# Two alternating spread buffers for the S4 input layout, with the related waits, the Scalar-queue issue point and the first-region size adjusted

A Trainium2 kernel in raw Bass, reviewed for correctness before it was run.

## The reference

~~~python
import numpy as np
import jax
import jax.numpy as jnp
def _softmax(x, axis=-1):
    return jax.nn.softmax(x, axis=axis)
def _gelu(x):
    return jax.nn.gelu(x, approximate=True)
def _silu(x):
    return jax.nn.silu(x)
def _sigmoid(x):
    return jax.nn.sigmoid(x)
def _layernorm(x, axis=-1, eps=1e-05):
    m = jnp.mean(x, axis=axis, keepdims=True)
    v = jnp.var(x, axis=axis, keepdims=True)
    return (x - m) / jnp.sqrt(v + eps)
def _scatter_add(tgt, idx, src, axis=0):
    return tgt.at[idx].add(src)
def _segment_sum(src, seg, n):
    return jax.ops.segment_sum(src, seg, n)
kernel_name = 'mk_hybrid_d1_jaxref_r4_97bbbd'
def setup_inputs(seed: int=0):
    np.random.seed(seed)
    _w = jnp.asarray
    def _L0_attn_a_setup():
        import jax, jax.numpy as jnp
        import numpy as np
        B, L, D = (2, 512, 256)
        H = 16
        HD = D // H
        WINDOW = 64
        def _window_mask(seq_len, window_size, dtype):
            half = window_size // 2
            i = jnp.arange(seq_len)[:, None]
            j = jnp.arange(seq_len)[None, :]
            allowed = jnp.abs(i - j) <= half
            return jnp.where(allowed, jnp.zeros((), dtype), jnp.asarray(-jnp.inf, dtype))
        key = jax.random.key(seed)
        k1, k2, k3 = jax.random.split(key, 3)
        s = 0.02
        return {'x': jax.random.normal(k1, (B, L, D), dtype=jnp.float32), 'w_qkv': jax.random.normal(k2, (D, 3 * D), dtype=jnp.float32) * s, 'b_qkv': jnp.zeros((3 * D,), dtype=jnp.float32), 'w_out': jax.random.normal(k3, (D, D), dtype=jnp.float32) * s, 'b_out': jnp.zeros((D,), dtype=jnp.float32)}
    _L0_attn_a_in = _L0_attn_a_setup()
    def _L0_attn_b_setup():
        import jax, jax.numpy as jnp
        import numpy as np
        B, L, H, N = (16, 256, 256, 64)
        def _s4_block(x, log_dt, A_real_log, A_imag, C_real, C_imag, D, W_out, b_out):
            Lq = x.shape[1]
            dt = jnp.exp(log_dt)
            A = -jnp.exp(A_real_log) + 1j * A_imag
            C = C_real + 1j * C_imag
            dtA = dt[:, None] * A
            coef = C * (jnp.exp(dtA) - 1.0) / A
            vand = jnp.exp(dtA[:, :, None] * jnp.arange(Lq, dtype=jnp.float32))
            kern = 2.0 * jnp.einsum('hn,hnl->hl', coef, vand).real
            n = 2 * Lq
            k_f = jnp.fft.rfft(kern, n=n)
            u_f = jnp.fft.rfft(x, n=n, axis=1)
            y = jnp.fft.irfft(u_f * k_f.T[None], n=n, axis=1)[:, :Lq, :]
            y = jax.nn.gelu(y + x * D)
            z = y @ W_out + b_out
            a, g = jnp.split(z, 2, axis=-1)
            return a * jax.nn.sigmoid(g)
        key = jax.random.key(seed)
        k = jax.random.split(key, 8)
        x = jax.random.normal(k[0], (B, L, H), dtype=jnp.float32)
        log_dt = np.log(0.001) + jax.random.uniform(k[1], (H,), dtype=jnp.float32) * (np.log(0.1) - np.log(0.001))
        A_real_log = jnp.log(0.5 * jnp.ones((H, N), dtype=jnp.float32))
        A_imag = jnp.pi * jnp.broadcast_to(jnp.arange(N, dtype=jnp.float32), (H, N))
        C_real = jax.random.normal(k[2], (H, N), dtype=jnp.float32) * 0.5 ** 0.5
        C_imag = jax.random.normal(k[3], (H, N), dtype=jnp.float32) * 0.5 ** 0.5
        D = jax.random.normal(k[4], (H,), dtype=jnp.float32)
        W_out = jax.random.normal(k[5], (H, 2 * H), dtype=jnp.float32) / np.sqrt(H)
        b_out = jnp.zeros((2 * H,), dtype=jnp.float32)
        return dict(x=x, log_dt=log_dt, A_real_log=A_real_log, A_imag=A_imag, C_real=C_real, C_imag=C_imag, D=D, W_out=W_out, b_out=b_out)
    _L0_attn_b_in = _L0_attn_b_setup()
    def _L0_ffn_setup():
        import jax, jax.numpy as jnp
        import numpy as np
        BLOCK = 16
        _GRID = jnp.array([0.0, 0.5, 1.0, 1.5, 2.0, 3.0, 4.0, 6.0], dtype=jnp.float32)
        _MID = jnp.array([0.25, 0.75, 1.25, 1.75, 2.5, 3.5, 5.0], dtype=jnp.float32)
        def fp4_quant_dequant(x):
            shape = x.shape
            xb = x.reshape(shape[:-1] + (shape[-1] // BLOCK, BLOCK))
            scale = jnp.max(jnp.abs(xb), axis=-1, keepdims=True) / 6.0
            scale = jnp.maximum(scale, jnp.float32(1e-12))
            xn = xb / scale
            idx = jnp.searchsorted(_MID, jnp.abs(xn))
            q = _GRID[idx] * jnp.sign(xn) * scale
            return q.reshape(shape)
        def fp4_linear(x, w):
            xq = fp4_quant_dequant(x)
            wq = fp4_quant_dequant(w)
            return jnp.einsum('bsk,nk->bsn', xq, wq)
        key = jax.random.key(seed)
        k1, k2, k3, k4 = jax.random.split(key, 4)
        H, I = (256, 704)
        x = jax.random.normal(k1, (4, 1024, H), dtype=jnp.float32)
        w_gate = jax.random.normal(k2, (I, H), dtype=jnp.float32) * 0.02
        w_up = jax.random.normal(k3, (I, H), dtype=jnp.float32) * 0.02
        w_down = jax.random.normal(k4, (H, I), dtype=jnp.float32) * 0.02
        return {'x': x, 'w_gate': w_gate, 'w_up': w_up, 'w_down': w_down}
    _L0_ffn_in = _L0_ffn_setup()
    _d = {'L0_attn_a_x': _L0_attn_a_in['x'], 'L0_attn_a_w_qkv': _L0_attn_a_in['w_qkv'], 'L0_attn_a_b_qkv': _L0_attn_a_in['b_qkv'], 'L0_attn_a_w_out': _L0_attn_a_in['w_out'], 'L0_attn_a_b_out': _L0_attn_a_in['b_out'], 'L0_attn_b_log_dt': _L0_attn_b_in['log_dt'], 'L0_attn_b_A_real_log': _L0_attn_b_in['A_real_log'], 'L0_attn_b_A_imag': _L0_attn_b_in['A_imag'], 'L0_attn_b_C_real': _L0_attn_b_in['C_real'], 'L0_attn_b_C_imag': _L0_attn_b_in['C_imag'], 'L0_attn_b_D': _L0_attn_b_in['D'], 'L0_attn_b_W_out': _L0_attn_b_in['W_out'], 'L0_attn_b_b_out': _L0_attn_b_in['b_out'], 'L0_ffn_w_gate': _L0_ffn_in['w_gate'], 'L0_ffn_w_up': _L0_ffn_in['w_up'], 'L0_ffn_w_down': _L0_ffn_in['w_down']}
    _x0 = _d['L0_attn_a_x']
    _d['L0_attn_a_x'] = jax.random.normal(jax.random.fold_in(jax.random.key(seed), 1), (4, 1024, 256), dtype=_x0.dtype)
    del _x0
    return _d
def reference(L0_attn_a_x, L0_attn_a_w_qkv, L0_attn_a_b_qkv, L0_attn_a_w_out, L0_attn_a_b_out, L0_attn_b_log_dt, L0_attn_b_A_real_log, L0_attn_b_A_imag, L0_attn_b_C_real, L0_attn_b_C_imag, L0_attn_b_D, L0_attn_b_W_out, L0_attn_b_b_out, L0_ffn_w_gate, L0_ffn_w_up, L0_ffn_w_down):
    def _L0_attn_a_ref(x, w_qkv, b_qkv, w_out, b_out):
        import jax, jax.numpy as jnp
        import numpy as np
        B, L, D = (2, 512, 256)
        H = 16
        HD = D // H
        WINDOW = 64
        def _window_mask(seq_len, window_size, dtype):
            half = window_size // 2
            i = jnp.arange(seq_len)[:, None]
            j = jnp.arange(seq_len)[None, :]
            allowed = jnp.abs(i - j) <= half
            return jnp.where(allowed, jnp.zeros((), dtype), jnp.asarray(-jnp.inf, dtype))
        b, l, d = x.shape
        qkv = x @ w_qkv + b_qkv
        qkv = qkv.reshape(b, l, 3, H, HD)
        q = jnp.transpose(qkv[:, :, 0], (0, 2, 1, 3))
        k = jnp.transpose(qkv[:, :, 1], (0, 2, 1, 3))
        v = jnp.transpose(qkv[:, :, 2], (0, 2, 1, 3))
        scale = 1.0 / np.sqrt(HD)
        scores = jnp.einsum('bhqd,bhkd->bhqk', q, k) * scale
        scores = scores + _window_mask(l, WINDOW, scores.dtype)[None, None]
        attn = jax.nn.softmax(scores, axis=-1)
        out = jnp.einsum('bhqk,bhkd->bhqd', attn, v)
        out = jnp.transpose(out, (0, 2, 1, 3)).reshape(b, l, d)
        return out @ w_out + b_out
    def _L0_attn_b_ref(x, log_dt, A_real_log, A_imag, C_real, C_imag, D, W_out, b_out):
        import jax, jax.numpy as jnp
        import numpy as np
        B, L, H, N = (16, 256, 256, 64)
        def _s4_block(x, log_dt, A_real_log, A_imag, C_real, C_imag, D, W_out, b_out):
            Lq = x.shape[1]
            dt = jnp.exp(log_dt)
            A = -jnp.exp(A_real_log) + 1j * A_imag
            C = C_real + 1j * C_imag
            dtA = dt[:, None] * A
            coef = C * (jnp.exp(dtA) - 1.0) / A
            vand = jnp.exp(dtA[:, :, None] * jnp.arange(Lq, dtype=jnp.float32))
            kern = 2.0 * jnp.einsum('hn,hnl->hl', coef, vand).real
            n = 2 * Lq
            k_f = jnp.fft.rfft(kern, n=n)
            u_f = jnp.fft.rfft(x, n=n, axis=1)
            y = jnp.fft.irfft(u_f * k_f.T[None], n=n, axis=1)[:, :Lq, :]
            y = jax.nn.gelu(y + x * D)
            z = y @ W_out + b_out
            a, g = jnp.split(z, 2, axis=-1)
            return a * jax.nn.sigmoid(g)
        return _s4_block(x, log_dt, A_real_log, A_imag, C_real, C_imag, D, W_out, b_out)
    def _L0_ffn_ref(x, w_gate, w_up, w_down):
        import jax, jax.numpy as jnp
        import numpy as np
        BLOCK = 16
        _GRID = jnp.array([0.0, 0.5, 1.0, 1.5, 2.0, 3.0, 4.0, 6.0], dtype=jnp.float32)
        _MID = jnp.array([0.25, 0.75, 1.25, 1.75, 2.5, 3.5, 5.0], dtype=jnp.float32)
        def fp4_quant_dequant(x):
            shape = x.shape
            xb = x.reshape(shape[:-1] + (shape[-1] // BLOCK, BLOCK))
            scale = jnp.max(jnp.abs(xb), axis=-1, keepdims=True) / 6.0
            scale = jnp.maximum(scale, jnp.float32(1e-12))
            xn = xb / scale
            idx = jnp.searchsorted(_MID, jnp.abs(xn))
            q = _GRID[idx] * jnp.sign(xn) * scale
            return q.reshape(shape)
        def fp4_linear(x, w):
            xq = fp4_quant_dequant(x)
            wq = fp4_quant_dequant(w)
            return jnp.einsum('bsk,nk->bsn', xq, wq)
        gate = fp4_linear(x, w_gate)
        y = fp4_linear(x, w_up)
        h = jax.nn.silu(gate) * y
        return fp4_linear(h, w_down)
    x = L0_attn_a_x
    x = x + _L0_attn_a_ref(_layernorm(x, axis=-1), L0_attn_a_w_qkv, L0_attn_a_b_qkv, L0_attn_a_w_out, L0_attn_a_b_out)
    x = x + _L0_ffn_ref(_layernorm(x, axis=-1), L0_ffn_w_gate, L0_ffn_w_up, L0_ffn_w_down)
    x = x + _L0_attn_b_ref(_layernorm(x, axis=-1), L0_attn_b_log_dt, L0_attn_b_A_real_log, L0_attn_b_A_imag, L0_attn_b_C_real, L0_attn_b_C_imag, L0_attn_b_D, L0_attn_b_W_out, L0_attn_b_b_out)
    x = x + _L0_ffn_ref(_layernorm(x, axis=-1), L0_ffn_w_gate, L0_ffn_w_up, L0_ffn_w_down)
    return x
_drawn_inputs = setup_inputs
def setup_inputs(seed=0):
    import zlib
    import numpy as np
    out = dict(_drawn_inputs(seed))
    spreads = {'L0_attn_a_b_qkv': (0.0, 0.1),
     'L0_attn_a_b_out': (0.0, 0.1),
     'L0_attn_b_A_real_log': (-0.6931471824645996, 0.2),
     'L0_attn_b_b_out': (0.0, 0.1)}
    factors = {'L0_attn_a_w_qkv': 3.796}
    for name, (base, spread) in spreads.items():
        noise = np.random.default_rng([zlib.crc32(name.encode()), seed]).standard_normal(out[name].shape)
        drawn = base * np.exp(spread * noise) if base else spread * noise
        out[name] = jnp.asarray(drawn.astype(out[name].dtype))
    for name, factor in factors.items():
        out[name] = (out[name] * factor).astype(out[name].dtype)
    return out
~~~

## The kernel before

This version passed the check below.

Parts that the change does not touch are left out, as marked.

~~~python
from contextlib import ExitStack
import numpy as np
import concourse.bass as bass
from concourse import mybir
F32 = mybir.dt.float32
BF16 = mybir.dt.bfloat16
I32 = mybir.dt.int32
ALU = mybir.AluOpType
ACT = mybir.ActivationFunctionType
AX = mybir.AxisListType
P = 128
BATCH, SEQ, D = 4, 1024, 256
DT = D // P
TPB = SEQ // P
NT = BATCH * TPB
HEADS, HD = 16, 16
HALF_WINDOW = 32
QW = 32
KW = QW + 2 * HALF_WINDOW
WPT = P // QW
QT = 64
KT = QT + 2 * HALF_WINDOW
TPT = P // QT
VC = HD + 1
FIRST_REGION = 48128
FF = 704
FFT = -(-FF // P)
BLOCK = 16
XB, HB = D // BLOCK, FF // BLOCK
WB = HB + XB
WN = FF + D
AHEAD = 4
DOWN = 4
LAY = 9
WSTEPS = NT + AHEAD
WIDE = 512
NARROW = FF - WIDE
WQUADS = 8
VALS, PARTS, TURNS = 4, 2, 3
MODES = 64
CH = 64
CPT = P // CH
SUB = CH // 2
NCHUNK = SEQ // CH
LA, LB = 32, 32
HC = 16
GN = HC * LB
GCH = D // HC
ROW = SEQ + P
TW = SEQ + CH
G, RING, INNER = 2, 8, 6
CPB = 8
QUARTERS = (4, 5, 7)
BY_ACT = (2, 6)
EPS = 1e-5
NEG = -1e30
TWO22 = float(2 ** 22)
CLAMP = 1.5 * TWO22
TIE = 1.0 - 2.0 ** -22
MAGIC = 1.5 * 2 ** 23
TWO_PI = 6.283184
ONES = float(np.array([0x3F803F80], np.uint32).view(np.float32)[0])
B_QKV, B_OUT, B_S4 = 0, 3 * D, 4 * D
LEAD = 7
DENSE = 12
FILL = 3
UNITS = 4 * NT
OVER = 31
RODE = NT + 5 - OVER - AHEAD - 1
HALVES = NT // 4
LAST = NT - 6
class Signals(dict):
    def __init__(self, nc, ctx):
        super().__init__()
        self.nc, self.ctx = nc, ctx
    def __missing__(self, name):
        self[name] = self.ctx.enter_context(self.nc.semaphore(name))
        return self[name]
class Count:
    def __init__(self):
        self.value = 0
    def up(self):
        self.value += 1
        return self.value
def hybrid_block_kernel(nc, a, out):
    pe, act, dve, pool, sp = nc.tensor, nc.scalar, nc.vector, nc.gpsimd, nc.sync
    with ExitStack() as ctx:
        s = Signals(nc, ctx)
        def sb(name, shape, dt, where=ctx):
            return where.enter_context(nc.sbuf_tensor(name, shape, dt))
        def dram(name, shape, dt):
            return nc.dram_tensor(name, shape, dt, kind="Internal").ap()
        banks = ctx.enter_context(nc.psum_tensor("banks", [P, 8, 512], F32))
        x = sb("x", [P, NT, D], F32)
        wgu = sb("w_gate_up", [P, 2, DT, 2, FF], BF16)
        wdn = sb("w_down", [P, 2, FFT, D], BF16)
        wqkv = sb("w_qkv", [P, 2, DT, 3 * D], BF16)
        wout = sb("w_out", [P, 2, DT, D], BF16)
        ws4 = sb("w_s4", [P, 2, DT, 2 * D], BF16)
        bias3 = sb("bias3", [3, 3 * D + D + 2 * D], BF16)
        ones3 = sb("ones3", [3, P], BF16)
        ident = sb("ident", [P, P], F32)
        flip = sb("flip", [P, P], F32)
        identb = sb("identb", [P, P], BF16)
        wmask = sb("wmask", [P, 3, KW], BF16)
        zeros = sb("zeros", [P, HEADS * VC], F32)
        mhalf = sb("mhalf", [P, 1], F32)
        stats = sb("stats", [P, 6, 6], F32)
        mv = sb("mv", [P, 6, 2], F32)
        rstd = sb("rstd", [P, 6, 1], F32)
        nbias = sb("nbias", [P, 6, 1], F32)
        f1_stats = sb("f1_stats", [P, 6], F32)
        f1_mv = sb("f1_mv", [P, NT, 2], F32)
        f1_rstd = sb("f1_rstd", [P, NT], F32)
        f1_nbias = sb("f1_nbias", [P, NT], F32)
        kern_rev = dram("kern_rev", [2, D, ROW], BF16)
        qk_rows = dram("qk_rows", [2, 2, 2, HEADS, HD, SEQ // 2], BF16)
        v_rows = dram("v_rows", [BATCH, SEQ + 2 * HALF_WINDOW, HEADS * VC], F32)
        b_rows = dram("b_rows", [3, 6 * D], BF16)
        xin = a["x"].rearrange("b (t p) d -> p (b t) d", p=P)
        xout = out.rearrange("b (t p) d -> p (b t) d", p=P)
        with ExitStack() as own:
            plain = [sb(f"plain{i}", [P, DT, D], F32, own) for i in range(3)]
            bcol = sb("bias_col", [P, 12], F32, own)
            bpart = sb("bias_part", [P, 3, 12], BF16, own)
            wq_val = sb("wq_val", [P, FF], F32, own)
            wq_mag = sb("wq_mag", [P, FF], F32, own)
            wq_sc = sb("wq_sc", [P, 2 * HB], F32, own)
            pn = sb("s4_parT", [P, 4, D], F32, own)
            ldt = sb("s4_ldt", [P, 2, D], F32, own)
            f, f32, dre, dre32, er, ei = (sb(f"s4s_{k}", [P, D], F32, own)
                                          for k in ("f", "f32", "dre", "dre32", "er", "ei"))
            al, be, th = er, ei, er
            cnt = sb("s4_cnt", [P, LB], F32, own)
            cnti = sb("s4_cnti", [P, LB], I32, own)
            ph = sb("s4_phase", [P, 4], F32, own)
            half_re = sb("s4_half", [P, 2], F32, own)
            drow = sb("s4_drow", [3, HC, LB], BF16, own)
            dvec = sb("s4_d", [3, D], F32, own)
            dsel = sb("s4_dsel", [3, D], BF16, own)
            e31 = sb("s4_e31", [3, LA], BF16, own)
            g_a, g_k, g_cos, g_sin, g_mag, g_P, g_Q = (sb(f"s4b_{k}", [P, GN], F32, own)
                                                       for k in ("a", "k", "cos", "sin", "mag", "P", "Q"))
            kh = [sb(f"s4_kh{i}", [LA, 2, GN], BF16, own) for i in range(2)]
            t1, t2 = g_a[:, 0:D], g_a[:, D:2 * D]
            re, im = g_Q[:, 0:D], g_Q[:, D:2 * D]
            cr, ci = g_P[:, 0:D], g_P[:, D:2 * D]
            par = g_mag[:].rearrange("p (j t a n) -> p j t a n", j=2, t=DT, a=2)
        def ffn_buffers(tag, own):
            return dict(wT=[sb(f"{tag}_wT{i}", [P, 2, WQUADS, P], BF16, own) for i in range(TURNS)],
                        st=[sb(f"{tag}_st{i}", [P, 2, WQUADS * P], BF16, own) for i in range(PARTS)],
                        val=[sb(f"{tag}_val{i}", [P, WN], F32, own) for i in range(VALS)],
                        sc=[sb(f"{tag}_sc{i}", [P, 2, WB], F32, own) for i in range(VALS)])
        with ExitStack() as own:
            ffn1 = ffn_buffers("f1", own)
            sp_xh = [sb(f"sp_xh{i}", [P, 2, D, 2], BF16, own) for i in range(2)]
            spread = sb("spread", [P, CPT, 2, D, 2], BF16, own)
        with ExitStack() as own:
            y = sb("s4_y", [P, NT, D], F32, own)
            yT = [sb(f"s4_yT{i}", [P, 2, DT, P], BF16, own) for i in range(2)]
            sg = [sb(f"s4_sg{i}", [P, D], F32, own) for i in range(2)]
            T_outer = [sb(f"s4_t{i}", [P, G, ROW], BF16, own) for i in range(INNER, RING)]
        sb("first_region", [P, FIRST_REGION], mybir.dt.int8)
        PT = 3
        with ExitStack() as own:
            at_xn = [sb(f"at_xn{i}", [P, D], F32, own) for i in range(2)]
            at_xT = [sb(f"at_xT{i}", [P, 2, DT, P], BF16, own) for i in range(2)]
            qk = sb("qk_hilo", [P, 2, DT, 2, SEQ // 2], BF16, own)
            Q = sb("q_stack", [P, HEADS // 2, SEQ], BF16, own)
            K = sb("k_stack", [P, 2, HEADS // 2, SEQ + 2 * HALF_WINDOW], BF16, own)
            vt = [sb(f"v_tok{i}", [P, HEADS, VC], F32, own) for i in range(2)]
            vw = [sb(f"v_win{i}", [KT, TPT, HEADS * VC], F32, own) for i in range(2)]
            pT = [sb(f"probsT{i}", [KT, 4, P], F32, own) for i in range(PT)]
            mx = sb("rowmax", [P, 2, HEADS], F32, own)
            nmax = sb("neg_max", [P, 2, 2, HEADS], BF16, own)
            nmaxT = sb("neg_maxT", [2 * HEADS, 2, P], BF16, own)
            kmask = sb("kmask", [KT, 3, P], BF16, own)
            rs = sb("rowsum", [P, 2, HEADS], F32, own)
            oh = [sb(f"heads_out{i}", [P, HEADS, HD], F32, own) for i in range(2)]
            oT = [sb(f"heads_outT{i}", [P, 2, DT, P], BF16, own) for i in range(2)]
        with ExitStack() as own:
            X = sb("s4_x", [P, D, CPT, TPB * BATCH, 2], BF16, own)
            T = [sb(f"s4_t{i}", [P, G, ROW], BF16, own) for i in range(INNER)] + T_outer
        with ExitStack() as own:
            ffn2 = ffn_buffers("f2", own)
        ffn = [ffn1, ffn2]
        B_ST, B_AV, B_O, B_X, B_QK, B_G = 2, 3, 4, 5, 6, 7
        B_GATE, B_UP, B_GU, B_Z, B_Y, B_D, B_MAG = 0, 1, 2, 3, 4, 5, 6
        mag = banks[:, B_MAG:B_MAG + 2, :].rearrange("p b n -> p (b n)")
        def doubling(g):
            t = T[g % RING]
            if g % 2:
                return t[0:CH, :, SUB:SUB + TW], t[CH:P, :, 0:TW]
            return t[CH:P, :, 0:TW], t[0:CH, :, SUB:SUB + TW]
        def quartering(g):
            t, p0 = T[g % RING], CH * (g % 2)
            return t[p0 + SUB:p0 + CH, :, 0:TW + SUB], t[p0:p0 + SUB, :, SUB // 2:SUB // 2 + TW + SUB]
        def ring_loaded(g):
            i, n = g % RING, g // RING + 1
            if i not in QUARTERS:
                return s[f"ring{i}"], 32 * n
            if g < INNER:
                return s[f"ring{i}"], 16
            return s[f"pool_ring{i}"], 16 * ((g - INNER) // RING + 1)
        def step_of(c):
            f, k = divmod(c, WSTEPS)
            return f, k, slice(0 if k < NT else D, WN if k >= AHEAD else D)
        def x_step(m):
            return m // NT * WSTEPS + m % NT
        def mask_kind(n):
            t = n % TPB
            return 0 if t == 0 else 2 if t == TPB - 1 else 1
        def matmul3(o, lhs, rhs, start, stop):
            pe.matmul(o, lhs[0], rhs[0], start=start, stop=False)
            pe.matmul(o, lhs[0], rhs[1], start=False, stop=False)
            return pe.matmul(o, lhs[1], rhs[0], start=False, stop=stop)
        def by_tile(bank):
            return bank.rearrange("p (c t) -> p c t", c=DT)
        STEPS = range(-LEAD, NT + 5)
        LAG = 8
# ... lines 221 to 224 left out
        WJOBS = [(r, min(P, FF - r * P)) for r in range(FFT)] + [(r, P) for r in range(DT)]
        WQ_SCALE, WQ_ABS, WQ_ROUND, WQ_TURN, WQ_HIGH, WQ_LOW = 3, 4, 7, (9, 12), (10, 13), (11, 14)
# ... lines 227 to 249 left out
        def sp_program():
            for i in range(8):
                sp.dma_start(x[:, 4 * i:4 * i + 4, :], xin[:, 4 * i:4 * i + 4, :]).then_inc(s[f"x_in{i}"], 16)
                if i == 0:
# ... lines 254 to 258 left out
                    sp.wait_ge(s["b_split"], 1)
                    for src, o, n in ((0, B_QKV, 6), (6, B_OUT, 2), (8, B_S4, 4)):
                        for k in range(3):
                            sp.dma_start(b_rows[k, o:o + P * n].rearrange("(p c) -> p c", c=n), bpart[:, k, src:src + n]
                                         ).then_inc(s["b_out"], 16)
                    sp.dma_start(dvec[:], a["D"].rearrange("(o n) -> o n", o=1).to_broadcast([3, D])).then_inc(s["d_in"], 16)
# ... lines 265 to 281 left out
            for j, name in enumerate(("C_real", "C_imag")):
                for dup in range(2):
                    sp.dma_start(par[:, j, :, dup, :], a[name].rearrange("(t p) n -> p t n", p=P)
                                 ).then_inc(s["par_in"], 16)
            for i, src in ((3, a["w_out"]), (4, a["w_s4"][:, 0:D]), (5, a["w_s4"][:, D:2 * D])):
                sp.wait_ge(s["w_low"], i - 2)
                sp.dma_start(plain[i - 3][:], src.rearrange("(t p) n -> p t n", p=P)).then_inc(s[f"plain_in{i - 3}"], 16)
            for k in STEPS:
                for u in range(4):
                    sp_slot(k, u, 4 * (k + LEAD) + u)
        def sp_slot(k, u, slot):
# ... lines 293 to 311 left out
            if u == 0 and 0 <= p < NT and p % 4 == 3:
# ... lines 313 to 319 left out
                for w in range(2):
                    for even in range(2):
                        for r, v in enumerate(((0, 1, 0), (0, 0, 1))[w]):
                            src = qk_rows[h, w, v].rearrange("(s e) d t -> e d s t", e=2)[even]
                            p0, c0 = 64 * even + 16 * r, h * (SEQ // 2) + w * HALF_WINDOW
                            dst = Q[p0:p0 + 16] if w == 0 else K[p0:p0 + 16, (half // 2) % 2]
                            sp.dma_start(dst[:, :, c0:c0 + SEQ // 2], src).then_inc(s[f"stacked{h}"], 16)
            n = k - 1
            if u == 2 and 0 <= n < NT:
# ... lines 329 to 338 left out
            if u == 3 and 0 <= n < NT:
# ... lines 340 to 344 left out
                if n == 0:
                    sp.wait_ge(s["v_edge"], 16 * 8)
                src = v_rows[b]
                src = bass.AP(tensor=src.tensor, offset=src.offset + t * P * HEADS * VC,
                              ap=[[HEADS * VC, KT], [QT * HEADS * VC, TPT], [1, HEADS * VC]])
                sp.dma_start(vw[n % 2][:], src).then_inc(s[f"v_win{n % 2}"], 16)
            w, j = wq_at(slot + 5)
            if j == 0:
# ... lines 353 to 370 left out
        def pool_program():
# ... lines 372 to 386 left out
            for k in STEPS:
# ... lines 388 to 403 left out
                if k >= OVER:
                    pool_feed(0, k - OVER - AHEAD - 1, step)
            for k in range(RODE, NT + DOWN + 2):
                if k == RODE:
                    pool_f1_rstd(NT // TPB - 1, settle)
                pool_feed(0, k, step)
            pool.wait_ge(s["kern_pad"], 32)
            pool.wait_ge(s["x_laid"], NT // 2)
            for g in range(INNER, D // G):
                if g % 8 in QUARTERS:
# ... lines 414 to 468 left out
        def pool_feed(f, k, step):
# ... lines 470 to 476 left out
            if f == 1 and 0 <= k + AHEAD + 2 < NT:
                m = NT + k + AHEAD + 2
                pool_rstd(m, 2 + m % 2, "f_aggr", "f_rstd", step)
            n = k - DOWN - 1
            if f == 0 and 0 <= n < NT and n % 2:
                pool_pair_rstd(n // 2, step)
# ... lines 483 to 543 left out
                    pool.wait_ge(s["kern_mm"], c)
                pool.tensor_tensor(v3(g_a), by_h(f), by_b, ALU.mult).then_inc(s["gen_a"], 1)
                pool.tensor_tensor(v3(g_P), by_h(f32), by_b, ALU.mult).then_inc(s["gen_p"], 1)
                pool.tensor_tensor(v3(g_mag), by_h(dre), by_b, ALU.mult)
                pool.tensor_tensor(v3(g_k), by_h(dre32), by_b, ALU.mult).then_inc(s["gen_mag"], 1)
            if j == 5:
                pool.wait_ge(s["d_split"], 1)
                pool.tensor_copy(drow[:, :, LB - 1:LB], dsel[:, hs].unsqueeze(2)).then_inc(s["gen_d"], 1)
        def pool_scale(c):
            f, k, cols = step_of(c)
            b, i = ffn[f], c % VALS
            blocks = slice(cols.start // BLOCK, cols.stop // BLOCK)
            nb = blocks.stop - blocks.start
            val = b["val"][i][:, cols].rearrange("p (n k) -> p n k", k=BLOCK)
            pool.wait_ge(s["f_recip"], c + 1)
            pool.tensor_tensor(val, val, b["sc"][i][:, 1, blocks].unsqueeze(2).to_broadcast([P, nb, BLOCK]), ALU.mult
                               ).then_inc(s["f_scaled"], 1)
        def pool_unit(c):
            f, k, cols = step_of(c)
            b, i = ffn[f], c % VALS
            blocks = slice(cols.start // BLOCK, cols.stop // BLOCK)
            nb = blocks.stop - blocks.start
            val = b["val"][i][:, cols].rearrange("p (n k) -> p n k", k=BLOCK)
            pool.wait_ge(s["f_quant"], c + 1)
            pool.tensor_tensor(val, val, b["sc"][i][:, 0, blocks].unsqueeze(2).to_broadcast([P, nb, BLOCK]), ALU.mult
                               ).then_inc(s["f_unit"], 1)
        def act_program():
            for k in STEPS:
                for u in range(4):
                    act_slot(k, u, 4 * (k + LEAD) + u)
                if k >= OVER:
                    act_feed(0, k - OVER - AHEAD - 1)
            for k in range(RODE, NT + LAY):
                act_feed(0, k)
            act_double(2)
            for b in range(D // CPB):
                for g in range(4 * b, 4 * b + 4):
                    act_double(g + 4)
                if b == 0:
                    continue
                act_gelu(b - 1)
            act_gelu(D // CPB - 1)
            for k in range(-AHEAD - 3, NT + 2):
                act_feed(1, k)
        def act_feed(f, k):
            c = f * WSTEPS + k + AHEAD
            if 0 <= k < NT:
                act_silu(f * NT + k)
            if f == 1 and 0 <= k + AHEAD + 3 < NT:
                act_y_high(k + AHEAD + 3)
            if -AHEAD <= k - 2 < NT:
                act_high(c - 2)
            n = k - DOWN - 2
            if f == 0 and 0 <= n < NT and n % 2:
                act_spread(n - 1)
            if -AHEAD <= k - 1 < NT:
                act_abs(c - 1)
            if f == 1 and 0 <= k + AHEAD + 2 < NT:
                act_gate(k + AHEAD + 2)
            if 0 <= k + AHEAD + 1 < NT:
                act_norm(f * NT + k + AHEAD + 1)
            n = k - DOWN - 3
            if f == 0 and LAST <= n < NT and n % 2:
                act.wait_ge(s["sp_low"], n + 1)
                act.wait_ge(s["x_laid"], n // 2)
                spread_half(act, n, 1)
            n = k - DOWN - 2
            if f == 0 and 0 <= n < NT and n % 2:
                act_spread(n)
            if f == 0 and 0 <= k + 1 - LAY < NT and (k + 1 - LAY) % 2:
                act_lay(k + 1 - LAY)
        def act_spread(n):
            act.wait_ge(s["sp_rstd"], n // 2 + 1)
            if n:
                act.wait_ge(s["sp_low"], n)
            xn = banks[:, B_Y, 0:D]
            act.activation(xn, x[:, n, :], ACT.Identity, bias=nbias[:, 4 + n % 2, :], scale=rstd[:, 4 + n % 2, :]
                           ).then_inc(s["sp_norm"], 1)
            act.wait_ge(s["sp_norm"], n + 1)
            if n >= 4 and n % 2 == 0:
                act.wait_ge(s["x_spread"], 64 * (n // 2 - 1))
            act.activation(sp_xh[n // 2 % 2][:, n % 2, :, 1], xn, ACT.Copy).then_inc(s["sp_high"], 1)
        def act_lay(n):
            b, i = divmod(n, TPB)
            act.wait_ge(s["x_spread"], 64 * (n // 2 + 1))
            if n == 1:
                act.wait_ge(s["a_res"], NT)
            words = X[:].rearrange("p d j n v -> p (d j n v)").bitcast(F32)
            words = words.rearrange("p (d j i b) -> p j d i b", d=D, j=CPT, b=BATCH)
            src = spread[:].rearrange("p j t d v -> p (j t d v)").bitcast(F32).rearrange("p (j t d) -> p j d t", j=CPT, t=2)
            for j in range(CPT):
                ins = act.activation(words[:, j, :, i - 1:i + 1, b], src[:, j], ACT.Copy)
            ins.then_inc(s["x_laid"], 1)
        def act_y_high(n):
            act.wait_ge(s["y_turned"], n + 1)
            if n >= 2:
                act.wait_ge(s["z"], n - 1)
            act.activation(yT[n % 2][:, 0], by_tile(banks[:, B_Y, 0:D]), ACT.Copy).then_inc(s["y_high"], 1)
        def act_gate(n):
            act.wait_ge(s["z"], n + 1)
            if n >= 2:
                act.wait_ge(s["gated"], n - 1)
            act.activation(sg[n % 2][:], z_bank(n)[:, D:2 * D], ACT.Tanh, scale=0.5).then_inc(s["sigmoid"], 1)
        def act_slot(k, u, slot):
            U = 4 * k + u
            p = k + LEAD
            if slot in W_SLOTS:
                i = W_SLOTS.index(slot)
                dst, c = WPIECES[i]
                act.wait_ge(s[f"plain_in{i % 3}"], 16 * (i // 3 + 1))
                act.activation(dst[:, 0, :, c:c + D], plain[i % 3][:], ACT.Copy).then_inc(s["w_high"], 1)
            if u == 3 and 0 <= k - 3 < NT:
                n = k - 3
                act.wait_ge(s["o_turned"], n + 1)
                if n >= 2:
                    act.wait_ge(s["out_proj"], n - 1)
                act.activation(oT[n % 2][:, 0], by_tile(banks[:, B_O, 0:D]), ACT.Copy).then_inc(s["o_high"], 1)
            if u == 0 and 0 <= p - 1 < NT:
                n = p - 1
                pos = (n % 4) * P
                act.wait_ge(s["v_proj"], n + 1)
                act.wait_ge(s["v_ones"], 1)
                if n >= 2:
                    act.wait_ge(s[f"v_row{n % 2}"], 16 * (n // 2))
                act.activation(vt[n % 2][:, :, 0:HD], banks[:, B_X, D:2 * D].rearrange("p (h d) -> p h d", h=HEADS),
                               ACT.Copy).then_inc(s["v_copied"], 1)
                act.wait_ge(s["qk_proj"], n + 1)
                if n >= 4:
                    act.wait_ge(s["qk_out"], 128 * (n // 4))
                act.activation(qk[:, :, :, 0, pos:pos + P], banks[:, B_QK, :].rearrange("p (w c t) -> p w c t", w=2, c=DT),
                               ACT.Copy).then_inc(s["qk_high"], 1)
            if u == 2 and p < NT:
                act.wait_ge(s["x_turned"], p + 1)
                if p >= 2:
                    act.wait_ge(s["v_proj"], p - 1)
                act.activation(at_xT[p % 2][:, 0], by_tile(banks[:, B_X, 0:D]), ACT.Copy).then_inc(s["x_high"], 1)
            act_wq(slot)
            if u < 3:
                act_gen(slot)
            V = U - LAG
            if 0 <= V < UNITS:
                act.wait_ge(s["scoresT"], V + 1)
                if V >= PT:
                    act.wait_ge(s["av"], V + 1 - PT)
                act.activation(pT[V % PT][:], banks[:, B_ST, :].rearrange("p (h t) -> p h t", h=4), ACT.Exp,
                               scale=float(HD) ** -0.5).then_inc(s["exp"], 1)
            if u == 3:
                act_gen(slot)
        def act_wq(slot):
            w, j = wq_at(slot)
            if j == WQ_ABS:
# ... lines 695 to 701 left out
            if half is not None:
                act.wait_ge(s["wq_turned"], wq_rounds(w) + half + 1)
                if w == FFT and half == 0:
                    act.wait_ge(s["wdn_zero"], 1)
                for dst, src in wq_copies(w, half, 0):
                    ins = act.activation(dst, src, ACT.Copy)
                ins.then_inc(s["wq_high"], 1)
        def act_gen(slot):
# ... lines 710 to 778 left out
        def dve_program():
# ... lines 780 to 783 left out
            for k in STEPS:
# ... lines 785 to 789 left out
                if k >= OVER:
                    dve_feed1(k - OVER - AHEAD - 1)
            for k in range(RODE, NT + DOWN + 2):
                dve_feed1(k)
            for g in range(4):
# ... lines 795 to 800 left out
            dve_sum(D // CPB - 1)
            for k in range(-AHEAD - 3, NT + DOWN + 1):
                c = WSTEPS + k + AHEAD
                if 0 <= k - DOWN - 1 < NT:
                    dve_resid(NT + k - DOWN - 1)
                n = k + AHEAD + 3
                if 0 <= n < NT:
# ... lines 808 to 828 left out
        def dve_feed1(k):
            c = k + AHEAD
            n = k - DOWN - 1
            if 0 <= n < NT:
                dve_resid(n)
# ... lines 834 to 837 left out
            if -AHEAD <= k < NT:
                dve_scales(c)
            n = k - DOWN - 2
            if 0 <= n < NT and n % 2:
                dve_spread_low(n - 1)
            if -AHEAD <= k - 1 < NT:
                dve_quant(c - 1)
            if 0 <= n < NT and n % 2:
                dve_spread_low(n)
            n = k - DOWN - 1
            if k < NT and 0 <= n < NT:
                dve_stats(n, 4 + n % 2, "sp_aggr", ("f_res", n + 1))
        def dve_spread_low(n):
            dve.wait_ge(s["sp_high"], n + 1)
            high, low = (sp_xh[n // 2 % 2][:, n % 2, :, v] for v in (1, 0))
            dve.tensor_tensor(low, banks[:, B_Y, 0:D], high, ALU.subtract).then_inc(s["sp_low"], 1)
        def dve_stats(n, slot, done, ready):
            if ready:
# ... lines 856 to 863 left out
        def dve_slot(k, u, slot):
            U = 4 * k + u
# ... lines 866 to 950 left out
        def dve_wq(slot):
# ... lines 952 to 982 left out
            if half is not None:
                dve.wait_ge(s["wq_high"], wq_rounds(w) + half + 1)
                for (dst, src), (high, _) in zip(wq_copies(w, half, 1), wq_copies(w, half, 0)):
                    ins = dve.tensor_tensor(dst, src, high, ALU.subtract)
                ins.then_inc(s["wq_low"], 1)
        def dve_gen(slot):
# ... lines 989 to 1023 left out
        def dve_gen_setup():
            def settle(ins):
                ins.then_inc(s["dve_step"], 1)
                dve.wait_ge(s["dve_step"], dve_step.up())
            def exp(dst, src, n):
                k, r, q, i = (t[:, 0:n] for t in (g_k, g_cos, g_sin, g_a))
                i = i.bitcast(I32)
                yield settle(dve.tensor_scalar(r, src, -87.0, 88.0, ALU.max, ALU.min))
                yield settle(dve.tensor_scalar(k, r, float(1 / np.log(2)), MAGIC, ALU.mult, ALU.add))
                yield settle(dve.tensor_scalar(k, k, MAGIC, None, ALU.subtract))
# ... lines 1034 to 1171 left out
        def dve_sum(b):
            src = banks[:, b % 4, :].rearrange("p (c n v) -> p c n v", c=CPB, v=2)
            dst = y[:, :, b * CPB:(b + 1) * CPB].rearrange("p n c -> p c n")
            dve.wait_ge(s["conv"], CPB // G * (b + 1))
            dve.tensor_reduce(dst, src, AX.X, ALU.add).then_inc(s["summed"], 1)
        def pe_program():
            for k in STEPS:
                for u in range(4):
                    pe_slot(k, u, 4 * (k + LEAD) + u)
            for k in range(NT + DOWN):
                if 0 <= k < NT:
                    pe_gate(k)
                    pe_up(k)
                if 0 <= k - DOWN < NT:
                    pe_down(k - DOWN)
            for b in range(D // CPB):
                pe_conv(b)
            for k in range(-AHEAD - 3, NT + DOWN):
                if 0 <= k < NT:
                    pe_gate(NT + k)
# ... lines 1192 to 1197 left out
                if 0 <= k < NT:
                    pe_up(NT + k)
                if 0 <= k - DOWN < NT:
                    pe_down(NT + k - DOWN)
        def pe_z(n):
            o = z_bank(n)
# ... lines 1204 to 1227 left out
        def pe_slot(k, u, slot):
            U = 4 * k + u
# ... lines 1230 to 1461 left out
        def pe_conv(b):
            if b == 0:
                pe.wait_ge(s["x_laid"], NT // 2)
            if b >= 4:
                pe.wait_ge(s["summed"], b - 3)
            for h in range(b * CPB, (b + 1) * CPB):
# ... lines 1468 to 1475 left out
                for w in [0, -1] + list(range(1, NCHUNK - 1)):
                    i0 = max(0, -(-w // 2))
                    u = SEQ - P - CH * w + SUB * (g % 2)
                    ins = pe.matmul(bank[:, 2 * BATCH * i0:2 * NT], T[g % RING][:, h % G, u:u + P],
                                    X[:, h, w % CPT, 0:NT - BATCH * i0, :].rearrange("p n v -> p (n v)"), start=(w == 0), stop=True,
                                    skip_group_check=True)
                if h % G == G - 1:
                    ins.then_inc(s["conv"], 1)
        WPIECES = [(wqkv, 0), (wqkv, D), (wqkv, 2 * D), (wout, 0), (ws4, 0), (ws4, D)]
        W_SLOTS = [0, 1, 2, 8, 10, 12]
        PAR_SLOTS = [1, 6]
        SETUP_PER_SLOT, SETUP_AT, POOL_PER_SLOT = 3, [8, 4, 4, 4], 4
        GEN_SINES = 13
        def sp_rest():
            for c in range(WSTEPS):
                sp_turn(c)
                n = c - AHEAD - DOWN
                if n >= 0:
                    sp_spread(n)
            for n in range(WSTEPS - AHEAD - DOWN, NT):
                sp_spread(n)
            sp.wait_ge(s["x_laid"], NT // 2)
            for g in range(INNER, D // G):
                if g % 8 in (0, 2):
                    for i in range(2):
                        sp.wait_ge(s["conv"], g + i - RING + 1)
                        load_half(g + i, 0)
                    for i in range(2):
                        load_half(g + i, 1)
                elif g % 8 == 6:
                    if g >= RING:
                        sp.wait_ge(s["conv"], g - RING + 1)
                    for v in range(2):
                        load_half(g, v)
            for c in range(WSTEPS, 2 * WSTEPS):
                sp_turn(c)
                n = c - WSTEPS - AHEAD - DOWN
                if n >= 0:
                    sp_store(n)
            for n in range(WSTEPS - AHEAD - DOWN, NT):
                sp_store(n)
            sp.wait_ge(s["stored"], 16 * NT)
        def sp_store(n):
            sp.wait_ge(s["f_res"], NT + n + 1)
            sp.dma_start(xout[:, n, :], x[:, n, :]).then_inc(s["stored"], 16)
        def sp_turn(c):
            f, k, cols = step_of(c)
            b = ffn[f]
            m = f * NT + k - TURNS
            sp.wait_ge(s["f_low"], c + 1)
            if 0 <= k - TURNS < NT:
                sp.wait_ge(s["f_up"], m + 1)
            if k - TURNS >= AHEAD:
                sp.wait_ge(s["f_down"], m - AHEAD + 1)
            sp.dma_start_transpose(b["wT"][c % TURNS][:].rearrange("p v q t -> p (v q) t"),
                                   b["st"][c % PARTS][:].rearrange("p v n -> p (v n)")
                                   ).then_inc(s[f"f_wT{c % PARTS}"], 16)
        def sp_spread(n):
            if n % 2:
                if n == 1:
                    sp.wait_ge(s["a_res"], NT)
                sp.wait_ge(s["sp_low"], n + 1)
                if n >= 3:
                    sp.wait_ge(s["x_laid"], n // 2)
                spread_half(sp, n, 0)
                if n < LAST:
                    spread_half(sp, n, 1)
            if n == 0:
                for i in range(2):
                    sp.wait_ge(s[f"kern_out{i}"], 16 * GCH)
                sp.wait_ge(s["kern_pad"], 32)
            if n < INNER:
                if n in QUARTERS:
                    load_quarter(sp, n)
                else:
                    for v in range(2):
                        load_half(n, v)
        def spread_half(queue, n, j):
            for q in range(CH // SUB):
                r0 = j * CH + q * SUB
                src = sp_xh[n // 2 % 2][r0:r0 + SUB].rearrange("p t d v -> p (t d v)")
                queue.dma_start(spread[q * CH:(q + 1) * CH, j].rearrange("p t d v -> p (t d v)"),
                                src.unsqueeze(1).to_broadcast([SUB, 2, 4 * D])).then_inc(s["x_spread"], 16)
        def load_half(g, v):
            n = (G - 1) * ROW + TW + SUB
            src = bass.AP(tensor=kern_rev.tensor, offset=kern_rev.offset + (v * D + g * G) * ROW, ap=[[1, SUB], [1, n]])
            dst = T[g % RING][CH * (g % 2) + v:CH * (g % 2 + 1):2].rearrange("p c u -> p (c u)")
            sp.dma_start(dst[:, 0:n], src).then_inc(ring_loaded(g)[0], 16)
        def load_quarter(queue, g):
            n = (G - 1) * ROW + TW + SUB + SUB // 2
            src = bass.AP(tensor=kern_rev.tensor, offset=kern_rev.offset + g * G * ROW,
                          ap=[[1, SUB // 2], [D * ROW, 2], [1, n]])
            dst = T[g % RING][CH * (g % 2):CH * (g % 2) + SUB].rearrange("p c u -> p (c u)")
            queue.dma_start(dst[:, 0:n], src).then_inc(ring_loaded(g)[0], 16)
        sp_program()
        sp_rest()
        pool_program()
        act_program()
        dve_program()
        pe_program()
_INS = {"x": "L0_attn_a_x", "w_qkv": "L0_attn_a_w_qkv", "b_qkv": "L0_attn_a_b_qkv", "w_out": "L0_attn_a_w_out",
        "b_out": "L0_attn_a_b_out", "log_dt": "L0_attn_b_log_dt", "A_real_log": "L0_attn_b_A_real_log",
        "A_imag": "L0_attn_b_A_imag", "C_real": "L0_attn_b_C_real", "C_imag": "L0_attn_b_C_imag",
        "D": "L0_attn_b_D", "w_s4": "L0_attn_b_W_out", "b_s4": "L0_attn_b_b_out", "w_gate": "L0_ffn_w_gate",
        "w_up": "L0_ffn_w_up", "w_down": "L0_ffn_w_down"}
def kernel(**inputs):
    import concourse.bacc as bacc
    from concourse.bass_utils import run_bass_kernel_spmd
    nc = bacc.Bacc("TRN2", target_bir_lowering=False, num_devices=1)
    arrays, aps = {}, {}
    for short, name in _INS.items():
        v = np.ascontiguousarray(inputs[name])
        arrays[f"in_{short}"] = v
        aps[short] = nc.dram_tensor(f"in_{short}", v.shape, mybir.dt.from_np(v.dtype), kind="ExternalInput").ap()
    out = nc.dram_tensor("out_x", (BATCH, SEQ, D), F32, kind="ExternalOutput").ap()
    hybrid_block_kernel(nc, aps, out)
    r = run_bass_kernel_spmd(nc, [arrays], core_ids=[0])
    return r.results[0]["out_x"]
~~~

## The change

The change gives the S4 input expansion two `spread` buffers in place of one, chosen by `n // 2 % 2`. The DMAs of one token pair can then start while ScalarE is still laying the previous pair into `X`. The `x_laid` waits are relaxed by one pair to match the second buffer, and the last Scalar-queue halves are issued directly after `act_spread(n)`. `FIRST_REGION` grows so that the reserved region still covers the enlarged group.

~~~diff
--- before.py
+++ after.py
@@ -21,9 +21,9 @@
 QT = 64
 KT = QT + 2 * HALF_WINDOW
 TPT = P // QT
 VC = HD + 1
-FIRST_REGION = 48128
+FIRST_REGION = 50048
 FF = 704
 FFT = -(-FF // P)
 BLOCK = 16
 XB, HB = D // BLOCK, FF // BLOCK
@@ -153,9 +153,9 @@
                         sc=[sb(f"{tag}_sc{i}", [P, 2, WB], F32, own) for i in range(VALS)])
         with ExitStack() as own:
             ffn1 = ffn_buffers("f1", own)
             sp_xh = [sb(f"sp_xh{i}", [P, 2, D, 2], BF16, own) for i in range(2)]
-            spread = sb("spread", [P, CPT, 2, D, 2], BF16, own)
+            spread = [sb(f"spread{i}", [P, CPT, 2, D, 2], BF16, own) for i in range(2)]
         with ExitStack() as own:
             y = sb("s4_y", [P, NT, D], F32, own)
             yT = [sb(f"s4_yT{i}", [P, 2, DT, P], BF16, own) for i in range(2)]
             sg = [sb(f"s4_sg{i}", [P, D], F32, own) for i in range(2)]
@@ -601,16 +601,15 @@
             if f == 1 and 0 <= k + AHEAD + 2 < NT:
                 act_gate(k + AHEAD + 2)
             if 0 <= k + AHEAD + 1 < NT:
                 act_norm(f * NT + k + AHEAD + 1)
-            n = k - DOWN - 3
-            if f == 0 and LAST <= n < NT and n % 2:
-                act.wait_ge(s["sp_low"], n + 1)
-                act.wait_ge(s["x_laid"], n // 2)
-                spread_half(act, n, 1)
             n = k - DOWN - 2
             if f == 0 and 0 <= n < NT and n % 2:
                 act_spread(n)
+                if n >= LAST:
+                    act.wait_ge(s["sp_low"], n + 1)
+                    act.wait_ge(s["x_laid"], n // 2 - 1)
+                    spread_half(act, n, 1)
             if f == 0 and 0 <= k + 1 - LAY < NT and (k + 1 - LAY) % 2:
                 act_lay(k + 1 - LAY)
         def act_spread(n):
             act.wait_ge(s["sp_rstd"], n // 2 + 1)
@@ -629,9 +628,9 @@
             if n == 1:
                 act.wait_ge(s["a_res"], NT)
             words = X[:].rearrange("p d j n v -> p (d j n v)").bitcast(F32)
             words = words.rearrange("p (d j i b) -> p j d i b", d=D, j=CPT, b=BATCH)
-            src = spread[:].rearrange("p j t d v -> p (j t d v)").bitcast(F32).rearrange("p (j t d) -> p j d t", j=CPT, t=2)
+            src = spread[n // 2 % 2][:].rearrange("p j t d v -> p (j t d v)").bitcast(F32).rearrange("p (j t d) -> p j d t", j=CPT, t=2)
             for j in range(CPT):
                 ins = act.activation(words[:, j, :, i - 1:i + 1, b], src[:, j], ACT.Copy)
             ins.then_inc(s["x_laid"], 1)
         def act_y_high(n):
@@ -1534,10 +1533,10 @@
             if n % 2:
                 if n == 1:
                     sp.wait_ge(s["a_res"], NT)
                 sp.wait_ge(s["sp_low"], n + 1)
-                if n >= 3:
-                    sp.wait_ge(s["x_laid"], n // 2)
+                if n >= 5:
+                    sp.wait_ge(s["x_laid"], n // 2 - 1)
                 spread_half(sp, n, 0)
                 if n < LAST:
                     spread_half(sp, n, 1)
             if n == 0:
@@ -1553,9 +1552,9 @@
         def spread_half(queue, n, j):
             for q in range(CH // SUB):
                 r0 = j * CH + q * SUB
                 src = sp_xh[n // 2 % 2][r0:r0 + SUB].rearrange("p t d v -> p (t d v)")
-                queue.dma_start(spread[q * CH:(q + 1) * CH, j].rearrange("p t d v -> p (t d v)"),
+                queue.dma_start(spread[n // 2 % 2][q * CH:(q + 1) * CH, j].rearrange("p t d v -> p (t d v)"),
                                 src.unsqueeze(1).to_broadcast([SUB, 2, 4 * D])).then_inc(s["x_spread"], 16)
         def load_half(g, v):
             n = (G - 1) * ROW + TW + SUB
             src = bass.AP(tensor=kern_rev.tensor, offset=kern_rev.offset + (v * D + g * G) * ROW, ap=[[1, SUB], [1, n]])
~~~

## The check

The check is the build for the chip, then a run in the instruction-level simulator with its race detector on. The run must end, and the outputs must be finite and agree with the reference within bounds. The ways it can end:

A. it passes
B. a data race: two accesses to the same memory (SBUF, PSUM or DRAM) that nothing orders, a PSUM bank conflict among them
C. a semaphore race: a wait that different increments can meet, or an increment or clear that is not ordered with a wait and can change what the wait sees
D. deadlock or hang: instructions wait on each other for ever, whether the build finds the cycle, the simulator stops, or the run times out
E. NaN or inf turns up in an output or on the way
F. wrong values: finite, but they differ from the reference by more than the check allows
G. a read of memory that was never written or still holds another tile's data, or an access out of bounds
H. the build refuses the kernel: no space, an operand or instruction that the hardware rules do not allow, or a check of the builder such as low-precision accumulation
I. the chip stops the program with an error

## The review, before the run

Write m = n // 2 for the pair of an odd n. Each pair issues four DMAs (two halves of two each), all on `s["x_spread"]`, for 64 increments per pair.

**Least trusted: `x_spread`, now shared by two pairs in flight.**
- The consumer `act_lay(n)` waits `act.wait_ge(s["x_spread"], 64 * (n // 2 + 1))`. That count means "pairs 0..m landed" only if pair m+1 cannot increment before the wait is met.
- The old issue guard was `x_laid >= n // 2`. Pair m went out only after pair m-1 was laid, hence after 64·m had been waited for, so one pair's increments were in flight.
- The new guard is `if n >= 5: sp.wait_ge(s["x_laid"], n // 2 - 1)`. Pair m now needs only pairs up to m-2 laid.

First occurrence: at n = 3 SP waits only for `sp_low >= 4`.
- On ScalarE, step k = 9 runs `act_spread(2)`, `act_spread(3)`, then `act_lay(1)`, which waits for `x_spread >= 64`.
- `sp_low` = 4 follows from `act_spread(3)`, before `act_lay(1)` has waited. SP can therefore issue pair 1 while pair 0's 64 increments are still arriving.
- 48 from pair 0 plus 16 from pair 1 meets the wait, and one quarter of `spread[0]` may be unwritten.

No other path orders it.
- The only other `x_spread` wait, `64 * (n // 2 - 1)` in `act_spread`, covers pairs up to m-2. Being on the same semaphore, it is ambiguous too: it protects reuse of `sp_xh[m % 2]` against pair m-2's reads, while pair m-1 may contribute counts.
- Sharing the SP queue does not help. The Trainium skill's DMA page says DMAs on one queue do not complete in order, and that two in flight on one semaphore can satisfy a wait early.
- From n = 27 the Scalar queue issues its half before `act_lay(n - 2)`, so the same program puts later increments ahead of the earlier wait.
- Other double-buffered streams here use a semaphore per slot (`v_win{n % 2}`, `f_wT{c % PARTS}`, `ring{i}`). This one does not.

The simulated time gap between pairs may be long, so values could come out right. An ordering-based detector should still object to the wait.

**Reuse of `spread[m % 2]`.** Its last reader is `act_lay` of pair m-2, and `x_laid >= m - 1` covers exactly that. Writer and reader index it alike. Safe apart from the count above.

**Space.**
- The ffn1 group is wT 12288 + st 8192 + val 15360 + sc 1920 + `sp_xh` 4096 + spread 8192 = 50048, exactly the new `FIRST_REGION`. The `s4_y` group is 46080; the setup group, padded to 32 bytes, is about 45952.
- Persistent tensors come to about 69600 and the largest second group (X 65536 + T 27648) to 93184.
- The total is about 212832 of about 208 KiB of usable bytes. It is close to the limit, so builder constants could matter.

**Aliasing.** `spread[1]` lies at 45952..50048, past the setup buffers, and overlaps only the tail of `T_outer[1]`. The loads of ring slots 6 and 7 wait `x_laid >= NT // 2`. By then all 1024 increments are required, so the last count is unambiguous. Safe.

**Deadlock.**
- For n = 27, 29, 31 ScalarE waits in step n+6 for `sp_low >= n + 1`. DVE produces it in its own step n+6, from `act_spread(n)` just issued and from earlier ScalarE work.
- `x_laid >= m - 1` was reached by `act_lay(n - 4)` two steps earlier. DVE's loop runs to k = 37, which includes n = 31.
- No cycle seen.

**Counts.** SP issues both halves up to n = 25; afterwards SP issues half 0 and ScalarE half 1. Total 16 · 64 = 1024, matching the final `act_lay(31)`.

**Shapes and numerics.** Each buffer keeps the old shape and views, and arithmetic is unchanged. `50048 % 32 == 0`, so the second region stays aligned for the f2 transposes.

Chances: A 10%, B 11%, C 62%, D 3%, E 1%, F 1%, G 1%, H 10%, I 1%.
Forecast: C.

## The result

The version failed with a semaphore race.

~~~text
SemaphoreRace: SP (I-823) increments semaphore 152:x_spread from 64 to 80 and is not ordered after Activation (I-4069)'s wait for it >= 64, which can be met by SP (I-806) (incremented it to 16), SP (I-807) (incremented it to 32), SP (I-808) (incremented it to 48), SP (I-809) (incremented it to 64) and also by SP (I-807) (incremented it to 32), SP (I-808) (incremented it to 48), SP (I-809) (incremented it to 64) and this update: on hardware the wait may pass after either.
~~~

## The repair

A later version passed the same check. Against the failing version:

~~~diff
--- before.py
+++ after.py
@@ -614,23 +614,23 @@
         def act_spread(n):
             act.wait_ge(s["sp_rstd"], n // 2 + 1)
             if n:
                 act.wait_ge(s["sp_low"], n)
             xn = banks[:, B_Y, 0:D]
             act.activation(xn, x[:, n, :], ACT.Identity, bias=nbias[:, 4 + n % 2, :], scale=rstd[:, 4 + n % 2, :]
                            ).then_inc(s["sp_norm"], 1)
             act.wait_ge(s["sp_norm"], n + 1)
             if n >= 4 and n % 2 == 0:
-                act.wait_ge(s["x_spread"], 64 * (n // 2 - 1))
+                act.wait_ge(s[f"x_spread{n // 2 % 2}"], 64 * (n // 4))
             act.activation(sp_xh[n // 2 % 2][:, n % 2, :, 1], xn, ACT.Copy).then_inc(s["sp_high"], 1)
         def act_lay(n):
             b, i = divmod(n, TPB)
-            act.wait_ge(s["x_spread"], 64 * (n // 2 + 1))
+            act.wait_ge(s[f"x_spread{n // 2 % 2}"], 64 * (n // 4 + 1))
             if n == 1:
                 act.wait_ge(s["a_res"], NT)
             words = X[:].rearrange("p d j n v -> p (d j n v)").bitcast(F32)
             words = words.rearrange("p (d j i b) -> p j d i b", d=D, j=CPT, b=BATCH)
             src = spread[n // 2 % 2][:].rearrange("p j t d v -> p (j t d v)").bitcast(F32).rearrange("p (j t d) -> p j d t", j=CPT, t=2)
             for j in range(CPT):
                 ins = act.activation(words[:, j, :, i - 1:i + 1, b], src[:, j], ACT.Copy)
             ins.then_inc(s["x_laid"], 1)
         def act_y_high(n):
@@ -1548,19 +1548,19 @@
                     load_quarter(sp, n)
                 else:
                     for v in range(2):
                         load_half(n, v)
         def spread_half(queue, n, j):
             for q in range(CH // SUB):
                 r0 = j * CH + q * SUB
                 src = sp_xh[n // 2 % 2][r0:r0 + SUB].rearrange("p t d v -> p (t d v)")
                 queue.dma_start(spread[n // 2 % 2][q * CH:(q + 1) * CH, j].rearrange("p t d v -> p (t d v)"),
-                                src.unsqueeze(1).to_broadcast([SUB, 2, 4 * D])).then_inc(s["x_spread"], 16)
+                                src.unsqueeze(1).to_broadcast([SUB, 2, 4 * D])).then_inc(s[f"x_spread{n // 2 % 2}"], 16)
         def load_half(g, v):
             n = (G - 1) * ROW + TW + SUB
             src = bass.AP(tensor=kern_rev.tensor, offset=kern_rev.offset + (v * D + g * G) * ROW, ap=[[1, SUB], [1, n]])
             dst = T[g % RING][CH * (g % 2) + v:CH * (g % 2 + 1):2].rearrange("p c u -> p (c u)")
             sp.dma_start(dst[:, 0:n], src).then_inc(ring_loaded(g)[0], 16)
         def load_quarter(queue, g):
             n = (G - 1) * ROW + TW + SUB + SUB // 2
             src = bass.AP(tensor=kern_rev.tensor, offset=kern_rev.offset + g * G * ROW,
                           ap=[[1, SUB // 2], [D * ROW, 2], [1, n]])
~~~

## Which parts matter

Each of these was run through the same check:

- only the part of the repair at lines 623 to 623 (from `act.wait_ge(s["x_spread"], 64 * (n // 2 - 1))`) of the failing version: failed with a semaphore race, as before
- only the part of the repair at lines 627 to 627 (from `act.wait_ge(s["x_spread"], 64 * (n // 2 + 1))`) of the failing version: deadlocked ("DeadlockException: Deadlock detected! / simulate(): machine quiescent with 43 timeline(s) still parked — deadlock: /   core 0 I-17872: parked on DeviceAcquire { device: Engine { engine: PE, component: WAIT_STAGE }, role: OTHER, parts: DeviceParts { mask: 65535, mode: 0 } }")
- only the part of the repair at lines 1557 to 1557 (from `src.unsqueeze(1).to_broadcast([SUB, 2, 4 * D])).then_inc(s["x_spread"]`) of the failing version: deadlocked ("DeadlockException: Deadlock detected! / simulate(): machine quiescent with 43 timeline(s) still parked — deadlock: /   core 0 I-17872: parked on DeviceAcquire { device: Engine { engine: PE, component: WAIT_STAGE }, role: OTHER, parts: DeviceParts { mask: 65535, mode: 0 } }")
- the repair without its part at lines 623 to 623 (from `act.wait_ge(s["x_spread"], 64 * (n // 2 - 1))`) of the failing version: deadlocked ("DeadlockException: Deadlock detected! / simulate(): machine quiescent with 50 timeline(s) still parked — deadlock: /   core 0 I-17950: parked on DeviceAcquire { device: Engine { engine: PE, component: WAIT_STAGE }, role: OTHER, parts: DeviceParts { mask: 65535, mode: 0 } }")
- the repair without its part at lines 627 to 627 (from `act.wait_ge(s["x_spread"], 64 * (n // 2 + 1))`) of the failing version: deadlocked ("DeadlockException: Deadlock detected! / simulate(): machine quiescent with 43 timeline(s) still parked — deadlock: /   core 0 I-17872: parked on DeviceAcquire { device: Engine { engine: PE, component: WAIT_STAGE }, role: OTHER, parts: DeviceParts { mask: 65535, mode: 0 } }")
- the repair without its part at lines 1557 to 1557 (from `src.unsqueeze(1).to_broadcast([SUB, 2, 4 * D])).then_inc(s["x_spread"]`) of the failing version: deadlocked ("DeadlockException: Deadlock detected! / simulate(): machine quiescent with 43 timeline(s) still parked — deadlock: /   core 0 I-17872: parked on DeviceAcquire { device: Engine { engine: PE, component: WAIT_STAGE }, role: OTHER, parts: DeviceParts { mask: 65535, mode: 0 } }")

## Why

**The fault.** One semaphore, `x_spread`, counts the DMAs of every token pair, and the change lets two pairs be in flight at once. Write m = n // 2. Each pair issues four DMAs in `spread_half`, each with `.then_inc(s["x_spread"], 16)`, so a pair adds 64. `act_lay(n)` waits `act.wait_ge(s["x_spread"], 64 * (n // 2 + 1))`. That value means "pairs 0..m have landed" only while no later pair can add to it before they have landed.

Before the change, `if n >= 3: sp.wait_ge(s["x_laid"], n // 2)` held pair m back until pair m-1 had been laid, so pair m-1's wait had passed. The new guard starts at `if n >= 5` and asks for one pair less.

**How the message comes about.** On ScalarE, `act_feed(0, 9)` runs `act_spread(2)`, `act_spread(3)` and then `act_lay(1)`, whose wait is for 64.
- `act_spread(3)` gives `sp_high` 4, and DVE's `dve_spread_low(3)` then gives `sp_low` 4.
- At n = 3 the guards in SP's `sp_spread` need only `sp_low >= 4`. Nothing there waits for `act_lay(1)`.
- The increments from 16 to 64 (I-806 to I-809) are pair 0's four DMAs. I-823, from 64 to 80, is the fifth increment, so it is the first DMA of pair 1.
- Three of pair 0's DMAs and this one also make 48 + 16 = 64. That is the second set of increments the tool lists.

Two waits ask for 64: `act_lay(1)` in step 9, and `act_spread(4)` in step 11. With only line 623 changed, the `act_spread` wait no longer names `x_spread`, yet the race remains. The wait in `act_lay` is therefore enough by itself.

**The repair.** Line 1557 sends each pair's increments to `x_spread0` or `x_spread1`, and line 627 makes `act_lay` wait on the same slot for `64 * (n // 4 + 1)`, which is 64 for each pair in that slot up to m. The next increments on that slot belong to pair m+2. Its guard is `x_laid >= m + 1`, which is reached only after pair m has been laid, so the wait has one meaning. This cures the fault, and the overlap of two pairs stays.

Line 623 must follow the renaming. Its new count, `64 * (n // 4)`, covers the slot's pairs up to m-2. The slot's next increments, pair m, come only after `act_spread(n + 1)`. By ScalarE's order this wait looks redundant: `act_lay(n - 3)`, two steps earlier, has already waited for the same value. Deleting it was not run.

**What the partial runs show.** Except for line 623 alone, every part deadlocked, because a wait and the increments then name different semaphores.
- With only 627, only 1557, all but 627, or all but 1557, `act_lay(1)` waits on a semaphore that nothing raises. These four runs print the same message.
- With all but 623, ScalarE gets past `act_lay(1)`. By the code it stops at `act_spread(4)`, which waits on the `x_spread` that nothing raises any more. That run parks a different instruction and 50 timelines instead of 43.

These deadlocks come from cutting the renaming apart and are not a second fault. `FIRST_REGION`, the second `spread` buffer, its indexing and the moved ScalarE issue point are the same in the passing version.

**Not settled.** The run stops at the first race. Whether later waits also race, among them those beside ScalarE's own halves from n = 27, and whether the values came out wrong, is not shown. Restoring the old guard while keeping two buffers was not run.

## On a chip

It could do harm: ScalarE may pass the wait with part of `spread[0]` not yet written and lay stale data into `X`, giving wrong values without an error. This rests on the Trainium skill's page "DMA: Bandwidth & Descriptors", which states that two in-flight DMAs sharing a semaphore can satisfy a wait before the earlier has landed, with stale reads observed on trn2. This kernel was not run on a chip, and the gap between pairs may make the case rare.

## The review in hindsight

The forecast was right, and the deciding step was comparing the relaxed guard with the meaning of the count: "Pair m now needs only pairs up to m-2 laid." The review then worked out the first trip, `act_spread(2)`, `act_spread(3)`, `act_lay(1)` against SP at n = 3, and reached "48 from pair 0 plus 16 from pair 1 meets the wait". That is the tool's second set of increments. It also pointed to the per-slot semaphores used elsewhere in the kernel, which is the form of the repair.

One step was asserted more widely than it was checked: "No other path orders it." As possible orderings, the lines after it treat only the other `x_spread` wait and the SP queue. In `sp_rest`, `sp_turn(11)` runs before `sp_spread(3)` and waits for `s["f_low"]`, `s["f_up"]` and `s["f_down"]`. Those could in principle have ordered SP behind the ScalarE wait that the tool names and were not mentioned. The tool's message shows that they do not.

## What to carry to other kernels

When a buffer goes from one slot to two and the guard is relaxed by one trip, check every semaphore that counts the fills as well as the buffer's readers. A cumulative count over DMAs means "trip m has landed" only if no later trip can increment before all of trip m has landed. If each slot gets its own semaphore, let each wait count only that slot's fills, check that the slot's next increments are still ordered after the wait (here by the `x_laid` guard of pair m+2), and change every increment and every wait together: here each partial renaming that touched the increments or the `act_lay` wait deadlocked.
